# A change to a kernel

A Trainium2 kernel in raw Bass. Each change is traced through the code before it is run; then its result is given, and at the end why.

## The inputs

The reference program's inputs, by name, type and shape:

~~~text
x: float32 [4, 750, 128]
L0_tok_Wl: float32 [124, 128]
L0_tok_bl: float32 [124]
L0_tok_bias: float32 [128]
L0_tok_Wc: float32 [512, 128, 31]
L0_tok_bc: float32 [512]
L0_tok_W2: float32 [128, 512]
L0_tok_b2: float32 [128]
L0_attn_W_qkv: float32 [128, 192]
L0_attn_W_out: float32 [64, 128]
L0_attn_b_out: float32 [128]
L0_ffn_Wa: float32 [3, 160, 160]
L0_ffn_ba: float32 [3, 160]
L0_ffn_Ws: float32 [3, 160, 160]
L0_ffn_bs: float32 [3, 160]
L1_attn_k: float32 [8, 128, 60, 60]
L1_attn_v: float32 [8, 128, 60, 60]
L1_attn_w_qkvs: float32 [128, 128]
L1_attn_fc_w: float32 [128, 128]
L1_attn_fc_b: float32 [128]
L1_attn_gamma: float32 [128]
L1_attn_beta: float32 [128]
L1_ffn_router_w: float32 [64, 128]
L1_ffn_bias: float32 [64]
L1_ffn_shared_w_gate: float32 [2, 64, 128]
L1_ffn_shared_w_up: float32 [2, 64, 128]
L1_ffn_shared_w_down: float32 [2, 128, 64]
L1_ffn_w_gate: float32 [64, 64, 128]
L1_ffn_w_up: float32 [64, 64, 128]
L1_ffn_w_down: float32 [64, 128, 64]
~~~

## The kernel

This version passes the check below. Parts that the changes do not touch are left out, as marked.

~~~python
from contextlib import ExitStack, contextmanager
import numpy as np
import concourse.bass as bass
from concourse import mybir
F32 = mybir.dt.float32
F16 = mybir.dt.float16
ALU = mybir.AluOpType
ACT = mybir.ActivationFunctionType
AX = mybir.AxisListType.X
B, T_IN, C = 4, 750, 128
HEADS, TAPS = 4, 31
HID = 512
MC = HID // 128
# ... lines 14 to 16 left out
HALF = T // 2
# ... lines 18 to 20 left out
ROW = HEADS * WIN
NW = 8
GW = 4
TP = NW * WT
# ... lines 25 to 45 left out
W_SCALE = 256.0
# ... lines 47 to 49 left out
EV, OD = (TAPS + 1) // 2, TAPS // 2
XP = TP // 2
WPIECE = 2 * (EV // 2) * 128
DOWN, ATTN, MIX, MAX = "down", "attn", "mix", "max"
MIX_SPAN, ATTN_SPAN = (1, 43), (3, 48)
ATTN_STEPS = ([("stats", 0), ("norm", 0), ("transpose", 0), ("query", 0), ("value", 0), ("score", 0), ("turn", 0)]
              + [x for r in range(R - 1) for x in (("score", r + 1), ("weigh", r), ("turn", r + 1))]
# ... lines 57 to 64 left out
WEIGHTS_AT = {12 * (m - 1) + at: (what, 2 * m + half) for m in range(1, MC)
# ... lines 66 to 68 left out
QUARTERS = 3 * MC * 4
# ... lines 70 to 78 left out
    last = dict((k, at) for at, k in max_steps(B - 1))
# ... lines 80 to 89 left out
    for row, (first, last) in ((mix, MIX_SPAN), (down + attn, ATTN_SPAN)):
# ... lines 91 to 117 left out
PAIR_T = {x: n + 1 for n, x in enumerate([("query", 0)] + [x for r in range(R) for x in (("turn", r), ("weigh", r))]
# ... lines 119 to 122 left out
POST_STEPS = [("pe", "turn", 0, 1, 0), ("act", "turn", 0, 2, 1), ("pe", "turn", 1, 2, 1), ("act", "turn", 1, 3, 2),
# ... lines 124 to 127 left out
              ("dve", "beta", 1, 17, 30), ("dve", "add", 0, 18, 32), ("dve", "add", 1, 19, 35),
# ... lines 129 to 137 left out
END_STEPS = [("dve", "sum", 0, 0, 45), ("dve", "sum", 1, 0, 46), ("dve", "stats", 0, 0, 47), ("dve", "stats", 1, 0, 48),
             ("dve", "stats", 2, 0, 49), ("act", "norm", 0, 0, 51), ("act", "norm", 1, 0, 52), ("dve", "add", 0, 0, 53),
             ("dve", "add", 1, 0, 54), ("dve", "stats", 3, 0, 55), ("dve", "stats", 4, 0, 56),
# ... lines 141 to 148 left out
for row, at in ((0, 11), (1, 16), (2, 21), (3, 26)):
    SOLO_STEPS += [("pe", "score", row, at), ("dve", "score", row, at + 1), ("act", "score", row, at + 2),
                   ("pe", "turn", row, at + 2), ("act", "turn", row, at + 3), ("pe", "weigh", row, at + 3),
                   ("dve", "weigh", row, at + 4)]
for row, at in ((4, 31), (5, 38)):
    SOLO_STEPS += [("pe", "early", row, at), ("act", "early", row, at + 1), ("pe", "score", row, at + 1),
                   ("dve", "score", row, at + 2), ("act", "score", row, at + 3), ("pe", "front", row, at + 3),
                   ("act", "front", row, at + 4), ("pe", "turn", row, at + 4), ("act", "turn", row, at + 5),
# ... lines 157 to 166 left out
        last = n + 1 == B
# ... lines 168 to 183 left out
    def link(self, ins):
        ins.then_inc(self.sem, 1)
        self.n += 1
        self.eng.wait_ge(self.sem, self.base + self.n)
    @contextmanager
    def loop(self, first, end, per):
        before = self.base + self.n - first * per
# ... lines 191 to 198 left out
    def take(self, *shape, dtype=F32):
        n = int(np.prod(shape))
        words = n if dtype == F32 else (n + 1) // 2
        assert self.at + words <= self.words, (self.at + words, self.words)
        piece = self.tensor[:, self.at:self.at + words]
        self.at += words
        if dtype != F32:
            piece = piece.bitcast(dtype)[:, 0:n]
        if len(shape) == 2:
            piece = piece.rearrange("p (a b) -> p a b", a=shape[0])
        if len(shape) == 3:
            piece = piece.rearrange("p (a b c) -> p a b c", a=shape[0], b=shape[1])
        return piece
def tower(nc, d, out):
    ctx = ExitStack()
    with ctx:
# ... lines 215 to 226 left out
        before = sb("before", [P, P], F16)
        bc_sb = sb("bc_sb", [128, MC])
        tokb = sb("tokb", [128, 1])
        w2_sb = sb("w2_sb", [128, MC, C])
# ... lines 231 to 259 left out
        region_k = Region(sb("region_k", [128, 2 * KSET]), 2 * KSET)
        wc = [[region_k.take(MC, n, 128, dtype=F16) for _ in range(2)] for n in (EV, OD, EV)]
        ys = [[[region_k.take(XP, dtype=F16) for _ in range(2)] for _ in range(3)] for _ in range(2)]
        zz_at = region_k.at
        zz = region_k.take(MC, T)
# ... lines 265 to 271 left out
        region_k.at = 0
# ... lines 273 to 284 left out
        xsum = gates32[:, 2 * ROW:2 * ROW + XP]
        region_c = Region(sb("region_c", [128, REGION_C]), REGION_C)
# ... lines 287 to 289 left out
        wo_sb = region_c.take(128)[0:64]
        w1_sb = region_c.take(128)
        fc_sb = region_c.take(128)
        region_c.at = 0
        xn = region_c.take(R, C)[0:P]
        yT = region_c.take(T)
        qg = region_c.take(T)
        v0 = region_c.take(R, C)[0:P]
        pr = region_c.take(T)[0:P]
        prT = region_c.take(T)[0:P]
        at_c = region_c.at
        region_c.at = 0
        wc_f = [region_c.take(WPIECE) for _ in range(2)]
        region_c.at = 0
# ... lines 304 to 310 stand in the diff
        bandT = [gates32[0:WIN, 2 * ROW:2 * ROW + HEADS * WT]]
        wq_sb = region_c.take(128)[0:64]
        wk_sb = region_c.take(128)[0:64]
        wv_sb = region_c.take(128)[0:64]
        wo_sb = region_c.take(128)[0:64]
        w1_sb = region_c.take(128)
        fc_sb = region_c.take(128)
        keys_at = region_c.at - 6 * 128
        ytmp = region_c.take(TP)
        xt = ytmp
        mask = region_c.take(2, TAPS)[0:WT]
        wmx = region_c.take(GW * HEADS)[0:WT]
        wsum = region_c.take(GW * HEADS)[0:WT]
        wrs = region_c.take(GW * HEADS)[0:WT]
# ... lines 325 to 327 left out
        region_k.at = zz_at
# ... lines 329 to 332 left out
        region_c.at = keys_at
        kf = [region_c.take(CH) for _ in range(2)]
        region_c.at = keys_at + CH
        k16 = region_c.take(CH, dtype=F16)
        region_c.at = keys_at + 2 * CH
# ... lines 338 to 344 left out
        region_c.at = keys_at
        wf = [region_c.take(NSEQ * 128 // NWP) for _ in range(2)]
        region_c.at = 2 * T
# ... lines 348 to 361 left out
        region_c.at = 3 * T
# ... lines 363 to 366 left out
        prT_l = xn_l.rearrange("p r c -> p (r c)")[:, 0:T]
        yT_l, qg_l = (gates32[:, n * T:(n + 1) * T] for n in range(2))
        region_c.at = 0
        ac = [region_c.take(MT) for _ in range(SETS)]
        assert region_c.at <= 2 * T
        region_k.at = KSET
        out_cm = region_k.take(MT)
        sg = [region_k.take(MT) for _ in range(SETS)]
        a_hi = [region_k.take(MT, dtype=F16) for _ in range(SETS)]
        a_lo = [region_k.take(MT, dtype=F16) for _ in range(SETS)]
        fin = region_k.take(MT // P, C)[0:P]
        gt = [gates32[:, n * MT:(n + 1) * MT] for n in range(SETS)]
        gates_dram = nc.dram_tensor("gates_dram", [E, B * T], F32).ap()
        band_dram = nc.dram_tensor("band_dram", [WT, NW, HEADS * WIN], F32).ap()
# ... lines 381 to 387 stand in the diff
            shifted_logits logits_exp msk_ready gates_ready gate_turned gates_out
            gate_ps up_ps up_free silu_done a_ready a_hi_ready a_lo_ready down_done
            out_cm_ready out_ps fin_ready fin_out""".split()
        s = {n: sem(n) for n in names}
        s_written = [sem(f"band_written{u}") for u in range(2)]
        s_wc = [sem(f"wc_in{u}") for u in range(2)]
        s_band = [sem(f"band_in{u}") for u in range(NBAND)]
        s_kf = [sem(f"kf_in{u}") for u in range(2)]
        s_vf = [sem(f"vf_in{u}") for u in range(2)]
        s_wf = [sem(f"wf_in{u}") for u in range(2)]
        s_tail = sem("tail_in")
        s_gt = [sem(f"gates_in{u}") for u in range(SETS)]
        s_vt = [sem(f"v_turned{u}") for u in range(2)]
        s_vt_tail = sem("v_tail_turned")
        def bank(n, parts=128):
            return ps[0:parts, n]
# ... lines 404 to 413 left out
        def product_bank(b, m, p):
            return (MC * b + m + p) % 2
# ... lines 416 to 436 left out
        def _(sp):
# ... lines 438 to 461 left out
                        sp.dma_start(dst[:], d[name]).then_inc(s["const_in"], 16)
                    for n, name in enumerate(row_loads):
                        sp.dma_start(rows[:, n, :], d[name].partition_broadcast(P)).then_inc(s["const_in"], 16)
            sp.wait_ge(s["y_ready"], 3 * B)
            def turn(b, c):
                u = TURN[b, c] % 2
                sp.wait_ge(s["v_split"], DONE[b, c])
                sp.dma_start_transpose(v_hi[b % 2][:, 4 * c:4 * c + 4, 0:C], vt[u][:, 0]).then_inc(s_vt[u], 16)
                sp.dma_start_transpose(v_lo[b % 2][:, 4 * c:4 * c + 4, :], vt[u][:, 1]).then_inc(s_vt[u], 16)
            def turn_tail(b):
                sp.wait_ge(s["v_split"], DONE[b, "tail"])
                sp.dma_start_transpose(v_hi[b % 2][:, KT:KT + 1, 0:C], vt_tail[:, 0]).then_inc(s_vt_tail, 16)
                sp.dma_start_transpose(v_lo[b % 2][:, KT:KT + 1, :], vt_tail[:, 1]).then_inc(s_vt_tail, 16)
            turns = list(TURN)
            def turn_of(n):
                b, c = turns[n]
                if n == 0:
                    sp.wait_ge(s["prod_full"], 3 * MC * B - 1)
                if (b, c) == (1, 0):
                    sp.wait_ge(s["shared_full"], len(SHARED))
                turn(b, c)
                if c == 0:
                    turn_tail(b)
            for b, c in ITEMS:
                if c == "tail":
                    if b:
                        sp.wait_ge(s["klo_ready"], 2 + DONE[b - 1, "tail"])
                        sp.wait_ge(s["v_split"], DONE[b - 1, "tail"])
                    sp.dma_start(kf_tail, d["k"][b, :, KT * KW:]).then_inc(s_tail, 16)
                    sp.dma_start(vf_tail, d["v"][b, :, KT * KW:]).then_inc(s_tail, 16)
                    continue
                n = TURN[b, c]
                u, at = n % 2, slice(c * CH, (c + 1) * CH)
                if n >= 2:
                    sp.wait_ge(s["klo_ready"], 2 + DONE[turns[n - 2]])
# ... lines 497 to 536 left out
        def _(pool):
            g = nc.gpsimd
            for name, n in (("klo_ready", 2), ("mx_free", 1),
                            ("up_free", SETS), ("down_done", SETS), ("fin_out", 16)):
                if n:
                    pool.sem_inc(s[name], n)
            g.memset(xsum, 0.0).then_inc(s["zero_ready"], 1)
# ... lines 544 to 555 left out
            for n in range(2 * MC):
# ... lines 557 to 560 left out
                g.tensor_tensor(wc_s[n % 2], e, o, ALU.add).then_inc(s["wc_sum"], 1)
                if n + 2 < 2 * MC:
# ... lines 563 to 565 left out
            def power_of_variance(n):
# ... lines 567 to 569 left out
                own.link(g.tensor_tensor(vare[:], mv[:, :, 1], eps[:], ALU.add))
                own.link(g.tensor_tensor(rstd[:], vare[:], power[:], ALU.pow))
                own.link(g.tensor_tensor(nbias[:], mv[:, :, 0], rstd[:], ALU.mult))
                g.tensor_tensor(nbias[:], zero6[:], nbias[:], ALU.subtract).then_inc(s["rstd_ready"], 1)
            def ones_columns(n):
                g.memset(v_hi[n][:, :, C:C + 1], 1.0).then_inc(s["ones_columns"], 1)
# ... lines 576 to 599 left out
            pool.wait_ge(s["prod_full"], 3 * MC * B - 2)
            own.link(g.memset(vt_tail, 0.0))
            def split_tail(b):
                kh, kl = k_hi[b % 2], k_lo[b % 2]
                if b == 1:
                    pool.wait_ge(s["prod_full"], 3 * MC * B)
# ... lines 606 to 609 left out
                g.tensor_tensor(kl[:, KT * KW:], kf_tail, kh[:, KT * KW:], ALU.subtract
# ... lines 611 to 614 left out
                g.tensor_tensor(vt_tail[:, 1, 0:TAIL], vf_tail, vt_tail[:, 0, 0:TAIL], ALU.subtract
                                ).then_inc(s["v_split"], 1)
            def split(b, c):
# ... lines 618 to 624 left out
                elif n == 1:
                    pool.wait_ge(s["first_ps"], R * NCH + 1)
                pool.wait_ge(s["ones_ready"], 1)
                own.link(g.tensor_copy(kh[:, at], kf[u]))
                g.tensor_tensor(kl[:, at], kf[u], kh[:, at], ALU.subtract).then_inc(s["klo_ready"], 1)
                own.link(g.tensor_copy(vt[u][:, 0], vf[u]))
                g.tensor_tensor(vt[u][:, 1], vf[u], vt[u][:, 0], ALU.subtract).then_inc(s["v_split"], 1)
            for b, c in ITEMS:
                if c == "tail":
                    if b == 2:
                        power_of_variance(3 * (B - 1) + 2)
                    split_tail(b)
                    if b == 1:
                        ones_columns(1)
                    continue
                split(b, c)
                if (b, c) == (0, 0):
                    pool.wait_ge(s["prod_full"], 3 * MC * B - 1)
                    ones_columns(0)
                if (b, c) == (1, 1):
                    power_of_variance(3 * (B - 1) + 1)
                if (b, c) == (2, 0):
                    power_of_variance(3 * (B - 1) + 3)
                if b >= 2:
                    tiles = [t for e, what, k, t, _ in POST_STEPS if (e, what) == ("dve", "stats") and k % 3 == 2]
                    for n, t in enumerate(tiles):
                        if t // 4 == c:
                            power_of_variance(3 * B + 2 * (b - 2) + n + 1)
            for n in range(2):
                power_of_variance(3 * B + 2 * (B - 2) + n + 1)
            pool.wait_ge(s["acc_ps"], B - 1)
            for n in range(3 * NWP):
                part = slice((n % NWP) * (NSEQ * 128 // NWP), (n % NWP + 1) * (NSEQ * 128 // NWP))
                hi, lo = ((wg_hi, wg_lo), (wu_hi, wu_lo), (wd_hi, wd_lo))[n // NWP]
                pool.wait_ge(s_wf[n % 2], 16 * (n // 2 + 1))
                own.link(g.tensor_scalar(wf[n % 2], wf[n % 2], X_SCALE, None, ALU.mult))
                own.link(g.tensor_copy(hi[:, part], wf[n % 2]))
                g.tensor_tensor(lo[:, part], wf[n % 2], hi[:, part], ALU.subtract).then_inc(s["wf_done"], 1)
            def low_part(n, u):
                pool.wait_ge(s["a_hi_ready"], n + 1)
                g.tensor_tensor(a_lo[u], ac[u], a_hi[u], ALU.subtract).then_inc(s["a_lo_ready"], 1)
# ... lines 666 to 671 left out
        def _(act):
# ... lines 673 to 676 left out
            for n in range(2):
                act.dma_start(band_dram.rearrange("p i (a n) -> p i a n", a=2)[:, :, n],
                              xsum[0:WT, 0:ROW // 2].unsqueeze(1).broadcast_to((WT, NW, ROW // 2))
                              ).then_inc(s["zero_out"], 16)
            def mix(b, what, k):
# ... lines 682 to 688 left out
                elif what == "band":
                    turn, bk = shared(b, what, k)
                    act.wait_ge(s["shared_full"], turn)
                    a.activation(bandT[k % 2 * (b == 0)], bank(bk, WIN)[:, 0:HEADS * WT], ACT.Copy
                                 ).then_inc(s["act_read"], 1)
                elif what == "split":
                    act.wait_ge(s["ysum_ready"], b + 1)
                    y = ytmp.rearrange("p (n two) -> p n two", two=2)
                    for n, src in enumerate((y[:, :, 0], y[:, :, 1], xsum)):
                        a.activation(ys[b % 2][n][0], src, ACT.Copy).then_inc(s["y_hi_done"], 1)
                elif what == "high":
# ... lines 700 to 702 left out
                    a.activation(wc[0][0][:, k // 2, at:at + 8], e, ACT.Copy, scale=W_SCALE)
                    n = 8 - k % 2
                    a.activation(wc[1][0][:, k // 2, at:at + n], o[:, 0:n], ACT.Copy, scale=W_SCALE
                                 ).then_inc(s["wc_hi_ready"], 1)
                elif what == "sums":
                    act.wait_ge(s["wc_sum"], k + 1)
                    a.activation(wc[2][0][:, k // 2, 8 * (k % 2):8 * (k % 2) + 8], wc_s[k % 2], ACT.Copy, scale=W_SCALE
                                 ).then_inc(s["wc_sum_hi"], 1)
            def normalise(dst, src, n, rs=range(R)):
                act.wait_ge(s["rstd_ready"], n)
                for r in rs:
                    last = a.activation(dst[:, r, :], src[:, r, :], ACT.Identity, bias=nbias[:, r:r + 1],
                                        scale=rstd[:, r:r + 1])
                if R - 1 in rs:
                    last.then_inc(s["norm_done"], 1)
            def attn(b, what, k):
# ... lines 719 to 721 left out
                elif (what, k) in PAIR_S and what != "value":
# ... lines 723 to 730 left out
                    else:
                        act.wait_ge(s["s_full"], NS * b + PAIR_S[what, k])
                        last = a.activation(halves(yT), two(bk), ACT.Copy)
                    last.then_inc(s["s_free"], 1)
                elif (what, k) == ("query", 0):
                    act.wait_ge(s["t_full"], NT * b + PAIR_T[what, k])
                    a.activation(halves(qg), two(bk + 2), ACT.Copy).then_inc(s["t_free"], 1)
                elif (what, k) == ("query", 1):
                    act.wait_ge(s["t_full"], NT * b + PAIR_T[what, k])
                    a.activation(halves(q_hi[:, b, :]), two(bk + 2), ACT.Copy).then_inc(s["q_hi_done"], 1)
                elif what == "turn":
                    act.wait_ge(s["t_full"], NT * b + PAIR_T[what, k])
                    last = a.activation(prT[:, 0:min(k + 1, 3) * P], bank(bk + 2, P)[:, 0:min(k + 1, 3) * P], ACT.Copy)
                    if k >= 3:
# ... lines 745 to 752 stand in the diff
            def weight_products():
                act.wait_ge(s["wprod_ps"], 1)
                for n, (dst, scale) in enumerate(((g0, 64 ** -0.5), (m0, 1.0), (g1, C ** -0.5), (m1, 1.0))):
                    last = a.activation(dst[:], bank(6)[:, 128 * n:128 * (n + 1)], ACT.Copy, scale=scale)
                last.then_inc(s["wprod_sb"], 1)
            for b in range(B):
                for m, p, quarter, early, steps in layer_order(b):
                    if (b, m, p, quarter) == (0, 1, 0, 0):
                        weight_products()
                    if quarter == 3:
                        product_done(b, m, p)
                    for kind, at, what, k in steps:
                        if kind == MIX:
# ... lines 766 to 779 left out
            def solo(b, what, k):
# ... lines 781 to 798 left out
                if what == "x":
                    last = a.activation(yT_l[:, half], bank(5)[:, 0:HALF], ACT.Copy)
                elif what == "query":
                    last = a.activation(qg_l[:, half], bank(5)[:, 0:HALF], ACT.Copy)
                elif what == "value":
                    last = a.activation(v0_l[:, 3 * k:3 * k + 3, :].rearrange("p r c -> p (r c)"),
                                        bank(5, P)[:, 0:3 * C], ACT.Copy)
                elif what == "early":
                    last = a.activation(pr_l[:, 0:HALF], bank(5, P)[:, 0:HALF], ACT.Copy)
                elif what == "front":
                    last = a.activation(prT_l[:, 0:HALF], bank(5, P)[:, 0:HALF], ACT.Copy)
                elif k < 4:
                    last = a.activation(prT_l[:, 0:n1], bank(5, P)[:, 0:n1], ACT.Copy)
                else:
                    last = a.activation(prT_l[:, HALF:(k + 1) * P], bank(5, P)[:, 0:(k - 2) * P], ACT.Copy)
                last.then_inc(s["post_free"], 1)
            def end(b, what, k):
# ... lines 816 to 821 left out
                if what == "x":
                    a.activation(xnT[:, half], bank(5)[:, 0:HALF], ACT.Copy).then_inc(s["post_free"], 1)
                else:
                    a.activation(q_hi[:, b, half], bank(5)[:, 0:HALF], ACT.Copy).then_inc(s["q_hi_done"], 1)
            def post(b, what, k):
# ... lines 827 to 831 left out
                elif what == "turn":
                    act.wait_ge(s["post_full"], USE[POST, b, what, k])
                    a.activation(xnT[:, half], bank(bk)[:, 0:HALF], ACT.Copy).then_inc(s["post_free"], 1)
                elif what == "x":
                    act.wait_ge(s["post_full"], USE[POST, b, what, k])
                    a.activation(xnT[:, half], bank(bk)[:, 0:HALF], ACT.Copy)
                    a.activation(q_hi[:, b, half], bank(bk)[:, 0:HALF], ACT.Copy).then_inc(s["post_free"], 1)
# ... lines 839 to 841 left out
                elif what == "gates":
# ... lines 843 to 845 left out
                    a.activation(gate_t[:, half], bank(bk, E)[:, 0:HALF], ACT.Copy).then_inc(s["gate_turned"], 1)
                    act.wait_ge(s["gate_turned"], 2 * b + k + 1)
                    act.sem_inc(s["post_free"], 1)
                    if k == 1:
                        act.dma_start(gates_dram[:, b * T:(b + 1) * T], gate_t).then_inc(s["gates_out"], 16)
            for b in range(B):
# ... lines 852 to 866 left out
                for r in range(3, R):
                    o = (r - 3) * (C + 1)
                    last = a.activation(y0[:, r, :], ps[0:P, 7, o:o + C], ACT.Copy, scale=rden[:, r:r + 1])
                last.then_inc(s["acc_free"], 1)
            def silu(n, u):
                act.wait_ge(s["gate_ps"], n + 1)
                act.wait_ge(s["up_free"], n + 1)
                a.activation(sg[u], bank(2 * u)[:, 0:MT], ACT.Silu, scale=1 / X_SCALE).then_inc(s["silu_done"], 1)
            def high_part(n, u):
                act.wait_ge(s["a_ready"], n + 1)
                act.wait_ge(s["down_done"], n + 1)
                a.activation(a_hi[u], ac[u], ACT.Copy).then_inc(s["a_hi_ready"], 1)
            def chunk_done(c):
# ... lines 880 to 882 left out
                a.activation(out_cm, bank(sum_bank(c))[:, 0:MT], ACT.Copy, scale=1 / (A_SCALE * X_SCALE)
# ... lines 884 to 896 left out
        def _(dve):
# ... lines 898 to 900 left out
            def mix(b, what, k):
                if what == "logits":
                    turn, bk = shared(b, what, k)
                    dve.wait_ge(s["shared_full"], turn)
                    n = GW * HEADS * TAPS
                    own.link(v.tensor_tensor(taps[k].rearrange("p (j h) k -> p j (h k)", j=GW),
                                             bank(bk, WT)[:, 0:n].rearrange("p (j n) -> p j n", j=GW),
                                             bl_sb.unsqueeze(1).broadcast_to((WT, GW, HEADS * TAPS)), ALU.add))
                    dve.sem_inc(s["dve_read"], 1)
                    edge = taps[k][:, 0:HEADS] if k == 0 else taps[k][:, (GW - 1) * HEADS:]
                    own.link(v.tensor_tensor(edge, edge, mask[:, k:k + 1, :].broadcast_to((WT, HEADS, TAPS)),
                                             ALU.add))
                    own.link(v.tensor_reduce(wmx, taps[k], AX, ALU.max))
                    v.tensor_tensor(taps[k], taps[k], wmx.unsqueeze(2).broadcast_to((WT, GW * HEADS, TAPS)),
                                    ALU.subtract).then_inc(s["shifted"], 1)
                    dve.wait_ge(s["shifted"], 2 * b + k + 1)
                elif what == "taps":
                    dve.wait_ge(s["exp_done"], 2 * b + k + 1)
                    own.link(v.tensor_reduce(wsum, taps[k], AX, ALU.add))
                    own.link(v.reciprocal(wrs, wsum))
                    v.tensor_tensor(taps[k], taps[k], wrs.unsqueeze(2).broadcast_to((WT, GW * HEADS, TAPS)),
                                    ALU.mult).then_inc(s["w_ready"], 1)
                elif what == "apply":
                    turn, bk = shared(b, what, k)
                    dve.wait_ge(s["shared_full"], turn)
                    for g in range(HEADS):
                        lo, hi = g * 32, (g + 1) * 32
                        last = v.tensor_scalar(ytmp[lo:hi, k * WT:(k + 1) * WT], ps[lo:hi, bk, g * WT:(g + 1) * WT],
                                               tokb[lo:hi, :], None, ALU.add)
                    own.link(last)
                    dve.sem_inc(s["dve_read"], 1)
# ... lines 932 to 939 stand in the diff
                        v.tensor_tensor(ys[b % 2][n][1], src, ys[b % 2][n][0], ALU.subtract
                                        ).then_inc(s["y_ready"], 1)
                elif what == "low":
                    dve.wait_ge(s["wc_hi_ready"], k + 1)
                    e, o = taps_of(k)
                    for p, src in enumerate((e, o[:, 0:8 - k % 2])):
                        at = slice(8 * (k % 2), 8 * (k % 2) + src.shape[1])
                        last = v.scalar_tensor_tensor(
                            out=wc[p][1][:, k // 2, at].rearrange("p t c -> p (t c)"),
                            in0=src.rearrange("p t c -> p (t c)"), scalar=W_SCALE,
                            in1=wc[p][0][:, k // 2, at].rearrange("p t c -> p (t c)"),
                            op0=ALU.mult, op1=ALU.subtract)
                    last.then_inc(s["wc_lo_ready"], 1)
                elif what == "sums":
                    dve.wait_ge(s["wc_sum_hi"], k + 1)
                    at = slice(8 * (k % 2), 8 * (k % 2) + 8)
                    v.scalar_tensor_tensor(
                        out=wc[2][1][:, k // 2, at].rearrange("p t c -> p (t c)"),
                        in0=wc_s[k % 2].rearrange("p t c -> p (t c)"), scalar=W_SCALE,
                        in1=wc[2][0][:, k // 2, at].rearrange("p t c -> p (t c)"),
                        op0=ALU.mult, op1=ALU.subtract).then_inc(s["wc_ready"], 1)
            def selu(b, m, odd, z):
                n = 2 * (MC * b + m) + odd
                bias = bc_sb[:, m:m + 1]
                v.tensor_scalar(zn, z, bias, 0.0, ALU.add, ALU.min).then_inc(s["zneg_ready"], 1)
                own.link(v.tensor_scalar(z, z, bias, 0.0, ALU.add, ALU.max))
                dve.wait_ge(s["zexp_done"], n + 1)
                own.link(v.tensor_scalar(zn, zn, -1.0, SELU_SCALE * SELU_ALPHA, ALU.add, ALU.mult))
                v.scalar_tensor_tensor(out=zz[:, m, :].rearrange("p (n two) -> p n two", two=2)[:, :, odd], in0=z,
                                       scalar=SELU_SCALE, in1=zn, op0=ALU.mult, op1=ALU.add
# ... lines 970 to 992 stand in the diff
                own.link(v.tensor_tensor(h[:, b * R + 3 * k:b * R + 3 * k + 3, :],
                                         bank(bk, P)[:, 0:3 * C].rearrange("p (r c) -> p r c", c=C),
                                         rows[:, 0:1, :].broadcast_to((P, 3, C)), ALU.add))
                dve.sem_inc(s["dve_read"], 1)
            def statistics(src, n, parts=range(3)):
                for part in parts:
                    if part < 2:
                        for r in range(3 * part, 3 * part + 3):
                            last = v.bn_stats(stats[:, r, :], src[:, r, :])
                        if part == 1:
                            own.link(last)
                        continue
                    if n > 1:
                        dve.wait_ge(s["rstd_ready"], n - 1)
# ... lines 1007 to 1011 left out
            def attn(b, what, k):
# ... lines 1013 to 1021 left out
                elif what == "score":
                    dve.wait_ge(s["s_full"], NS * b + PAIR_S[what, k])
                    diag = bank(bk + k // 3, P)[:, (k % 3) * P:(k % 3 + 1) * P]
                    own.link(v.tensor_tensor(diag, diag, causal[:], ALU.add))
# ... lines 1026 to 1030 left out
                    dve.sem_inc(s["nmax_ready"], 1)
                elif what == "weigh":
                    own.link(v.tensor_reduce(den[:, k:k + 1], sums[:, k, 0:1 + k // 3], AX, ALU.add))
                    own.link(v.reciprocal(rden[:, k:k + 1], den[:, k:k + 1]))
                    dve.wait_ge(s["t_full"], NT * b + PAIR_T[what, k])
                    own.link(v.scalar_tensor_tensor(out=x[:, k, :], in0=bank(bk + 2, P)[:, 0:C],
                                                    scalar=rden[:, k:k + 1], in1=x[:, k, :],
                                                    op0=ALU.mult, op1=ALU.add))
                    dve.sem_inc(s["t_free"], 1)
                elif (what, k) == ("stats", 1):
                    own.link(v.tensor_tensor(x, x, rows[:, 1:2, :].broadcast_to((P, R, C)), ALU.add))
                    statistics(x, 3 * b + 2)
                elif (what, k) == ("stats", 2):
                    dve.wait_ge(s["norm_done"], 3 * b + 2)
                    own.link(v.tensor_tensor(x, x, xn, ALU.add))
                    statistics(x, 3 * b + 3)
                elif (what, k) == ("query", 1):
                    dve.wait_ge(s["q_hi_done"], b + 1)
                    own.link(v.tensor_tensor(halves(q_lo[:, b, :]), two(bk + 2), halves(q_hi[:, b, :]), ALU.subtract))
                    dve.sem_inc(s["t_free"], 1)
                    dve.sem_inc(s["q_done"], 1)
            def shifts(b):
# ... lines 1053 to 1055 left out
                for r in range(R):
                    last = v.tensor_scalar((shift[b % 2] if b else shift0)[:, r, :], ident[0:P, 0:P], nm[:, r:r + 1],
                                           None, ALU.mult)
# ... lines 1059 to 1091 left out
            def low_part(b, t, u, parts=KW):
                dve.wait_ge(s["exp_sum"], TILES * b + t + 1)
                v.tensor_tensor(halves(p_lo[u][0:parts]), two(2 * u, parts), halves(p_hi[u][0:parts]),
                                ALU.subtract).then_inc(s["lo_ready"], 1)
# ... lines 1096 to 1109 left out
            def solo(b, what, k):
# ... lines 1111 to 1113 left out
                elif what == "score":
# ... lines 1115 to 1117 left out
                    own.link(v.tensor_tensor(diag, diag, causal[:], ALU.add))
# ... lines 1119 to 1124 left out
                    dve.sem_inc(s["nmax_ready"], 1)
                else:
                    dve.wait_ge(s["post_full"], USE[SOLO, b, what, k])
                    own.link(v.tensor_reduce(den[:, k:k + 1], sums[:, k, 0:1 + k // 4], AX, ALU.add))
                    own.link(v.reciprocal(rden[:, k:k + 1], den[:, k:k + 1]))
                    own.link(v.scalar_tensor_tensor(out=x[:, k, :], in0=bank(5, P)[:, 0:C], scalar=rden[:, k:k + 1],
                                                    in1=x[:, k, :], op0=ALU.mult, op1=ALU.add))
                    dve.sem_inc(s["post_free"], 1)
            def end(b, what, k):
                x, y = h[:, b * R:(b + 1) * R, :], xres[:, b * R:(b + 1) * R, :]
                xh, yh = (z[:, 3 * (k % 2):3 * (k % 2) + 3, :] for z in (x, y))
                if what == "sum":
                    own.link(v.tensor_tensor(xh, xh, rows[:, 1:2, :].broadcast_to((P, 3, C)), ALU.add))
                elif what == "stats":
                    statistics(x, 3 * b + 2 + k // 3, (k % 3,))
                elif what == "add":
                    dve.wait_ge(s["norm_done"], 3 * b + 2)
                    own.link(v.tensor_tensor(xh, xh, yh, ALU.add))
                else:
                    half = slice(k * HALF, (k + 1) * HALF)
                    dve.wait_ge(s["q_hi_done"], b + k + 1)
                    own.link(v.tensor_tensor(q_lo[:, b, half], bank(5)[:, 0:HALF], q_hi[:, b, half], ALU.subtract))
                    dve.sem_inc(s["post_free"], 1)
                    dve.sem_inc(s["q_done"], 1)
            def post(b, what, k):
# ... lines 1150 to 1152 left out
                if what == "fc":
                    dve.wait_ge(s["post_full"], USE[POST, b, what, k])
                    part = x[:, 3 * k:3 * k + 3, :]
                    own.link(v.tensor_tensor(part, part, bank(bk, P)[:, 0:3 * C].rearrange("p (r c) -> p r c", c=C),
                                             ALU.add))
                    dve.sem_inc(s["post_free"], 1)
                elif what == "sum":
                    own.link(v.tensor_tensor(xh, xh, rows[:, 2:3, :].broadcast_to((P, 3, C)), ALU.add))
                elif what == "stats":
                    statistics(x if k < 3 else y, 3 * B + 2 * b + k // 3 + 1, (k % 3,))
                elif what in ("gamma", "beta"):
                    dve.wait_ge(s["norm_done"], 3 * B + 2 * b + 1)
                    n = 3 if what == "gamma" else 4
                    own.link(v.tensor_tensor(xh, xh, rows[:, n:n + 1, :].broadcast_to((P, 3, C)),
                                             ALU.mult if what == "gamma" else ALU.add))
                elif what == "add":
                    own.link(v.tensor_tensor(yh, yh, xh, ALU.add))
                elif what == "low":
                    half = slice(k * HALF, (k + 1) * HALF)
                    dve.wait_ge(s["post_free"], USE[POST, b, "x", k])
                    own.link(v.tensor_tensor(q_lo[:, b, half], xnT[:, half], q_hi[:, b, half], ALU.subtract))
                elif what == "logits":
# ... lines 1175 to 1177 left out
                    own.link(v.tensor_tensor(probs[:, :, 0:E], logits, den[:].unsqueeze(2).broadcast_to((P, R, E)),
                                             ALU.subtract))
                    dve.sem_inc(s["post_free"], 1)
                    dve.sem_inc(s["shifted_logits"], 1)
                    v.memset(probs[:, :, E:E + 2], -1.0)
                    v.memset(top6, -1.0)
                elif what == "exp":
                    dve.wait_ge(s["logits_exp"], b + 1)
                    own.link(v.tensor_reduce(den[:], probs[:, :, 0:E], AX, ALU.add))
                    own.link(v.reciprocal(rden[:], den[:]))
                    own.link(v.tensor_tensor(probs[:, :, 0:E], probs[:, :, 0:E],
                                             rden[:].unsqueeze(2).broadcast_to((P, R, E)), ALU.mult))
# ... lines 1190 to 1196 left out
                elif what == "choose":
# ... lines 1198 to 1201 left out
                    if k:
                        own.link(v.tensor_scalar(msk, rep[:, :, 0:E], -1.5, None, ALU.is_lt))
                        dve.sem_inc(s["msk_ready"], 1)
                elif what == "share":
                    own.link(v.tensor_reduce(den[:], top8[:, :, 0:TOPK], AX, ALU.add))
                    own.link(v.tensor_scalar(den[:], den[:], 1e-9, None, ALU.add))
                    own.link(v.reciprocal(rden[:], den[:]))
                    own.link(v.tensor_tensor(probs[:, :, 0:E], probs[:, :, 0:E], msk, ALU.mult))
                    own.link(v.tensor_tensor(probs[:, :, 0:E], probs[:, :, 0:E],
                                             rden[:].unsqueeze(2).broadcast_to((P, R, E)), ALU.mult))
                elif what == "place":
                    dve.wait_ge(s["post_full"], USE[POST, b, what, k])
                    own.link(v.tensor_tensor(slot[:, :, 0:E], bank(bk, P)[:, 0:R * E].rearrange("p (r e) -> p r e", e=E),
                                             carry[:].unsqueeze(1).broadcast_to((P, R, E)), ALU.add))
                    v.tensor_scalar(slot[:, :, 0:E], slot[:, :, 0:E], float(CAP), X_SCALE, ALU.is_lt, ALU.mult)
                    own.link(v.tensor_tensor(carry[:], carry[:], bank(bk, P)[:, R * E:R * E + E], ALU.add))
                    dve.sem_inc(s["post_free"], 1)
                elif (what, k) == ("gates", 0):
                    own.link(v.tensor_tensor(gate2, slot[:, :, 0:E], probs[:, :, 0:E], ALU.mult))
                    dve.sem_inc(s["gates_ready"], 1)
            for b in range(B):
# ... lines 1223 to 1245 left out
                dve.sem_inc(s["rden_ready"], 1)
                for r in range(3):
                    o = r * (C + 1)
                    last = v.tensor_scalar(y0[:, r, :], ps[0:P, 6, o:o + C], rden[:, r:r + 1], None, ALU.mult)
                last.then_inc(s["acc_free"], 1)
            def product(n, u, m, turn):
                gated = bank(2 * u + 1)[:, 0:MT]
                dve.wait_ge(s["up_ps"], n + 1)
                dve.wait_ge(s_gt[u], 32 * turn)
                v.scalar_tensor_tensor(out=gated, in0=gated, scalar=A_SCALE / X_SCALE ** 2, in1=gt[u],
                                       op0=ALU.mult, op1=ALU.mult).then_inc(s["gated_ready"], 1)
# ... lines 1257 to 1259 left out
                v.tensor_tensor(ac[u], sg[u], gated, ALU.mult).then_inc(s["a_ready"], 1)
                dve.wait_ge(s["a_ready"], n + 1)
                dve.sem_inc(s["up_free"], 1)
            def shared_product(n, u):
# ... lines 1264 to 1266 left out
                own.link(v.scalar_tensor_tensor(out=ac[u], in0=sg[u], scalar=A_SCALE * 0.5 / X_SCALE,
                                                in1=bank(2 * u + 1)[:, 0:MT], op0=ALU.mult, op1=ALU.mult))
                dve.sem_inc(s["up_free"], 1)
                dve.sem_inc(s["a_ready"], 1)
            def chunk_done(c):
                dve.wait_ge(s["out_ps"], c + 1)
                dve.wait_ge(s["fin_out"], 16 * (c + 1))
                own.link(v.tensor_tensor(fin, bank(turn_bank(c), P).rearrange("p (r c) -> p r c", c=C),
                                         h[:, c * (MT // P):(c + 1) * (MT // P), :], ALU.add))
                dve.sem_inc(s["fin_ready"], 1)
# ... lines 1277 to 1288 left out
        def _(pe):
# ... lines 1290 to 1314 left out
            def down(b, k):
                pe.wait_ge(s["z_ready"], 2 * MC * (b + 1))
                _, bk, left, _ = SHARED[DOWN, b, "h", k]
                pe.wait_ge(s[left[0]], left[1])
                for r in range(3):
                    t = (3 * k + r) * P
                    for m in range(MC):
                        last = mm(bank(bk, P)[:, r * C:(r + 1) * C], zz[:, m, t:t + P], w2_sb[:, m, :],
                                  start=(m == 0), stop=(m == MC - 1))
                last.then_inc(s["shared_full"], 1)
            def attn(b, what, k):
# ... lines 1326 to 1359 left out
                elif what == "turn":
# ... lines 1361 to 1369 left out
            def first_maximum(n):
                if n == 0:
                    pe.wait_ge(s["q_done"], 1)
                pe.wait_ge(s["k16_ready"], n // R + 1)
                slot, left = max_slot(n), slot_before(n)
                if left is not None:
                    pe.wait_ge(s["first_free"], left + 1)
                elif slot == 3:
                    pe.wait_ge(s["dve_read"], SHARED[DOWN, B - 2, "h", 1][3])
                q, keys = q_hi[:, 0, n % R * P:(n % R + 1) * P], k16[n // R % 2]
                if n == R * NCH:
                    for r in range(R):
                        last = mm(bank(3, P)[:, r * TAIL:(r + 1) * TAIL], q_hi[:, 0, r * P:(r + 1) * P],
                                  keys[:, 0:TAIL], start=True, stop=True)
                else:
# ... lines 1385 to 1405 stand in the diff
                            first_maximum(row)
                    mm(o, wh[:, m, j], xh[:, j:j + w], start=(j == 0), stop=False)
                    mm(o, wh[:, m, j], xl[:, j:j + w], start=False, stop=False)
                    last = mm(o, wl[:, m, j], xh[:, j:j + w], start=False, stop=(j == n - 1))
                if quarter == 3:
                    last.then_inc(s["prod_full"], 1)
                for row in early[1:]:
                    first_maximum(row)
            pe.wait_ge(s["mix_in"], MIX_IN)
            pe.wait_ge(s["ones_ready"], 1)
            for what, k in MIX_ALONE:
                mix(0, what, k)
            def weight_products():
                pe.wait_ge(s["const_in"], CONST_IN)
# ... lines 1420 to 1423 left out
            for b in range(B):
                for m, p, quarter, early, steps in layer_order(b):
# ... lines 1426 to 1428 left out
                    if b == 0 and (m, p, quarter) == (MC - 1, 2, 3):
# ... lines 1430 to 1439 left out
            def solo(b, what, k):
# ... lines 1441 to 1459 left out
                elif what in ("front", "turn"):
                    first = 3 if what == "turn" and k >= 4 else 0
# ... lines 1462 to 1482 left out
            def post(b, what, k):
# ... lines 1484 to 1487 left out
                if what == "turn":
# ... lines 1489 to 1557 left out
            def weigh(b, t, u, parts=KW, row=None):
# ... lines 1559 to 1569 left out
                if b == 0 and t == 0:
                    pe.wait_ge(s["ones_columns"], 1)
# ... lines 1572 to 1582 left out
                last.then_inc(s["pv_done"], 1)
            def zero_sums(start):
                for w in range(2):
                    last = mm(bank(6 + w, P)[:, 0:3 * (C + 1)], ones16[0:1, 0:P], zrow[:, 0:3 * (C + 1)],
                              start=start, stop=not start, skip_group_check=True)
                return last
            pe.wait_ge(s["s_free"], NS * (B - 1))
            pe.wait_ge(s["t_free"], NT * (B - 1))
            pe.wait_ge(s["q_done"], B - 1)
            for b in range(B):
                if b:
                    pe.wait_ge(s["klo_ready"], 2 + DONE[b, NCH - 1])
                    for n in (TURN[b, NCH - 2], TURN[b, NCH - 1]):
                        pe.wait_ge(s_vt[n % 2], 32 * (n // 2 + 1))
# ... lines 1597 to 1603 stand in the diff
                zero_sums(True)
                if b == 0:
# ... lines 1606 to 1612 stand in the diff
                if b + 1 < B:
                    prepare_tail(b + 1)
                def eight(i, last):
                    for t in range(8):
                        u = t // 4
                        first, second, third = (((i, u, 3 * (t // 2 % 2) + k) if b + 1 < B else None) for k in range(3))
                        early = first if t % 2 == 0 else None
                        if last and t == 7:
                            key_scores(b, KT, 0, TAIL)
                        else:
                            key_scores(b, 8 * i + t + 1, (t + 1) % 2, row=early)
                        if third and t % 2:
                            maximum_of(b + 1, *third)
                        weigh(b, 8 * i + t, t % 2, row=second if t % 2 == 0 else None)
# ... lines 1627 to 1633 left out
            def up(n):
# ... lines 1635 to 1638 left out
                for k, (wh, wl) in enumerate(((wg_hi, wg_lo), (wu_hi, wu_lo))):
                    o = bank(2 * u + k)[:, 0:MT]
                    mm(o, wh[:, bass.ds(sq * 128, 128)], xh, start=True, stop=False)
                    mm(o, wh[:, bass.ds(sq * 128, 128)], xl, start=False, stop=False)
                    last = mm(o, wl[:, bass.ds(sq * 128, 128)], xh, start=False, stop=True)
# ... lines 1644 to 1687 left out
def _pieces(w):
    w = w.reshape(MC, 128, C, TAPS).transpose(0, 2, 3, 1)
    out = np.zeros((2 * MC, C, WPIECE // 128, 128), w.dtype)
    for n in range(2 * MC):
# ... lines 1692 to 1694 left out
    return out.reshape(2 * MC, C, WPIECE)
def _laid_out(i):
# ... lines 1697 to 1701 left out
    d = {
# ... lines 1703 to 1708 left out
        "bc": f(np.asarray(i["L0_tok_bc"]).reshape(MC, 128).T),
        "W2T": f(np.asarray(i["L0_tok_W2"]).T.reshape(MC, 128, C).transpose(1, 0, 2)),
# ... lines 1711 to 1757 left out
~~~

## The check

Each version is built for the chip and then run in the instruction-level simulator with its race detector on. The run must end, and the outputs must be finite and agree with the reference within bounds. A version can fail by a data race, a semaphore race, a deadlock, NaN or inf, wrong values, a read of memory that it has not written, or a refusal by the build. The simulator fills memory that was never written with NaN and refuses most reads of bytes that still belong to an earlier tile.

## Change 1, to the kernel above

~~~diff
--- before.py
+++ after.py
@@ -304,7 +304,7 @@
         p_hi = [region_c.take(T, dtype=F16) for _ in range(2)]
         p_lo = [region_c.take(T, dtype=F16) for _ in range(2)]
         region_c.at = at_c
-        even_sb = region_c.take(HALF + 1)
+        even_sb = region_c.take(HALF)
         z_even = region_c.take(HALF)
         z_odd = region_c.take(HALF)
         zn = region_c.take(HALF)
@@ -381,7 +381,7 @@
         names = """mix_in const_in ones_ready warm_done gated_ready dve_own pool_own wprod_ps wprod_sb zero_ready zero_out
             x_in shifted exp_done w_ready ysum_ready y_hi_done y_ready
             shared_full act_read dve_read wc_hi_ready wc_lo_ready wc_sum wc_sum_hi wc_ready
-            prod_full prod_free zneg_ready zexp_done z_ready ones_columns
+            prod_full prod_free prod_copied zneg_ready zexp_done z_ready ones_columns
             s_full s_free t_full t_free nmax_ready norm_done var_ready rstd_ready q_hi_done q_done
             post_full post_free k16_in k16_ready first_ps first_free klo_ready v_split mx_ps mx_free shift_ready
             st_ps p_hi_ready exp_sum lo_ready pv_done acc_ps acc_free rden_ready wf_done
@@ -745,8 +745,17 @@
                         last = a.activation(prT[:, HALF:(k + 1) * P], bank(bk + 3, P)[:, 0:(k - 2) * P], ACT.Copy)
                     last.then_inc(s["t_free"], 1)
             def product_done(b, m, p):
+                n = 2 * (MC * b + m)
+                if p < 2:
+                    act.wait_ge(s["prod_full"], 3 * (MC * b + m) + p + 1)
+                    if n + p:
+                        act.wait_ge(s["prod_free"], n - 1 + 2 * p)
+                    if p and n:
+                        act.wait_ge(s["z_ready"], n)
+                    a.activation((even_sb, z_odd)[p], bank(product_bank(b, m, p))[:, 0:HALF], ACT.Copy,
+                                 scale=1 / W_SCALE).then_inc(s["prod_copied"], 1)
                 if p:
-                    act.wait_ge(s["zneg_ready"], 2 * (MC * b + m) + p)
+                    act.wait_ge(s["zneg_ready"], n + p)
                     a.activation(zn, zn, ACT.Exp).then_inc(s["zexp_done"], 1)
             for what, k in MIX_ALONE:
                 mix(0, what, k)
@@ -932,8 +941,9 @@
                 elif what == "split":
                     own.link(v.memset(ytmp[:, T_IN:TP], 0.0))
                     y = ytmp.rearrange("p (n two) -> p n two", two=2)
-                    own.link(v.tensor_tensor(xsum[:, 0:XP - 1], y[:, 0:XP - 1, 1], y[:, 1:XP, 0], ALU.add))
+                    v.tensor_tensor(xsum[:, 0:XP - 1], y[:, 1:XP, 0], y[:, 0:XP - 1, 1], ALU.subtract)
                     own.link(v.tensor_copy(xsum[:, XP - 1:XP], y[:, XP - 1:XP, 1]))
+                    own.link(v.tensor_tensor(y[:, :, 0], y[:, :, 0], y[:, :, 1], ALU.subtract))
                     dve.sem_inc(s["ysum_ready"], 1)
                     for n, src in enumerate((y[:, :, 0], y[:, :, 1], xsum)):
                         dve.wait_ge(s["y_hi_done"], 3 * b + n + 1)
@@ -970,23 +980,15 @@
                                        ).then_inc(s["z_ready"], 1)
                 dve.wait_ge(s["z_ready"], n + 1)
             def product_done(b, m, p):
-                bk = product_bank(b, m, p)
-                dve.wait_ge(s["prod_full"], 3 * (MC * b + m) + p + 1)
                 if p == 0:
-                    own.link(v.tensor_scalar(even_sb, bank(bk)[:, 0:HALF + 1], 1 / W_SCALE, None, ALU.mult))
-                    dve.sem_inc(s["prod_free"], 1)
-                elif p == 1:
-                    v.scalar_tensor_tensor(out=z_even, in0=bank(bk)[:, 0:HALF], scalar=1 / W_SCALE,
-                                           in1=even_sb[:, 0:HALF], op0=ALU.mult, op1=ALU.add)
-                    own.link(v.scalar_tensor_tensor(out=z_odd, in0=bank(bk)[:, 0:HALF], scalar=-1 / W_SCALE,
-                                                    in1=even_sb[:, 1:HALF + 1], op0=ALU.mult, op1=ALU.subtract))
-                    dve.sem_inc(s["prod_free"], 1)
-                    selu(b, m, 0, z_even)
-                else:
-                    own.link(v.scalar_tensor_tensor(out=z_odd, in0=bank(bk)[:, 0:HALF], scalar=1 / W_SCALE,
-                                                    in1=z_odd, op0=ALU.mult, op1=ALU.add))
-                    dve.sem_inc(s["prod_free"], 1)
-                    selu(b, m, 1, z_odd)
+                    return
+                n, z = MC * b + m, (z_even, z_odd)[p - 1]
+                dve.wait_ge(s["prod_full"], 3 * n + p + 1)
+                dve.wait_ge(s["prod_copied"], 2 * n + p)
+                own.link(v.scalar_tensor_tensor(out=z, in0=bank(product_bank(b, m, p))[:, 0:HALF], scalar=1 / W_SCALE,
+                                                in1=(even_sb, z_odd)[p - 1], op0=ALU.mult, op1=ALU.add))
+                dve.sem_inc(s["prod_free"], 1)
+                selu(b, m, p - 1, z)
             def down(b, k):
                 turn, bk = shared(b, "h", k, DOWN)
                 dve.wait_ge(s["shared_full"], turn)
@@ -1385,21 +1387,25 @@
                     last = mm(bank(slot, P), q, keys, start=True, stop=True)
                 last.then_inc(s["first_ps"], 1)
             def conv(b, m, p, quarter, early):
-                n = (EV, OD, EV)[p]
+                n = (EV, EV, OD)[p]
                 if quarter == 0:
                     turn = 3 * (MC * b + m) + p
                     if turn >= 2:
-                        pe.wait_ge(s["prod_free"], turn - 1)
+                        done, last = (turn - 2) // 3, (turn - 2) % 3
+                        if last < 2:
+                            pe.wait_ge(s["prod_copied"], 2 * done + last + 1)
+                        if last:
+                            pe.wait_ge(s["prod_free"], 2 * done + last)
                     if m == 0:
                         pe.wait_ge(s["y_ready"], 3 * b + p + 1)
                     if b == 0 and p == 0:
                         pe.wait_ge(s["wc_lo_ready"], 2 * (m + 1))
-                    if b == 0 and p == 2:
+                    if b == 0 and p == 1:
                         pe.wait_ge(s["wc_ready"], 2 * (m + 1))
-                w = HALF + (p == 0)
+                w = HALF
                 o = bank(product_bank(b, m, p))[:, 0:w]
                 xh, xl = ys[b % 2][p]
-                wh, wl = wc[p]
+                wh, wl = wc[(0, 2, 1)[p]]
                 for j in range(4 * quarter, min(4 * quarter + 4, n)):
                     if j % 4 == 2:
                         for row in early[:1]:
@@ -1597,7 +1603,7 @@
                     pe.wait_ge(s_vt_tail, 32 * (b + 1))
                     pe.wait_ge(s["ones_columns"], 2)
                 else:
-                    pe.wait_ge(s["prod_free"], 3 * MC * B)
+                    pe.wait_ge(s["prod_free"], 2 * MC * B)
                 key_scores(b, 0, 0)
                 if b:
                     pe.wait_ge(s["acc_free"], 2 * b)
@@ -1606,7 +1612,7 @@
                     pe.wait_ge(s["first_free"], R * NCH + 1)
                     for k in range(2):
                         down(B - 1, k)
-                    pe.wait_ge(s["prod_free"], 3 * MC * B)
+                    pe.wait_ge(s["prod_free"], 2 * MC * B)
                     pe.wait_ge(s["dve_read"], SHARED[DOWN, B - 1, "h", 1][3])
                 if b + 2 == B:
                     pe.wait_ge(s["q_done"], B + 1)
~~~

### Trace

1. Hunks in order.
 - `even_sb` loses one word, so `z_even`, `z_odd` and `zn` after it in region_c move down one word.
 - A semaphore `prod_copied` is added.
 - ACT `product_done` now copies products 0 and 1 from PSUM into `even_sb` and `z_odd`.
 - DVE "split" makes `xsum` a difference and rewrites the even half of `ytmp` in place.
 - DVE `product_done` has one `scalar_tensor_tensor` for p=1 and one for p=2; p=0 returns.
 - PE `conv`: tap counts become (EV, EV, OD), weights `wc[(0, 2, 1)[p]]`, width HALF, new bank-release waits, and the `wc_ready` wait moves to p=1.
 - Two waits on `prod_free` go from 3*MC*B to 2*MC*B.

2. Algebra. Let E and O be the even and odd taps, a[n] the even samples and c[n] the odd ones. Product 0 is E*(a-c), product 1 is (E+O)*c, and product 2 is O*(a[n+1]-c[n]). DVE p=1 gives product 1 + product 0 = E*a + O*c, the even output. DVE p=2 gives product 2 + product 1 = E*c[n] + O*a[n+1], the odd output. Both are right. The `tensor_tensor` order is in0=`y[:, 1:XP, 0]`, in1=`y[:, 0:XP - 1, 1]` with subtract, so its sign is right.

3. Edges. EV=16, OD=15. `prT_l` cut to T, six rows and 31 taps on 750 samples fit T=720, HALF=360 (T's own line is left out). The 16-tap products read up to column 359+15=374 and product 2 reads up to 373. Outputs 718 and 719 need samples 748 and 749, which are columns 374. No column beyond XP is read.

4. Split order on DVE. The `xsum` subtract is unlinked, the copy after it is linked, then the in-place subtract is linked. Could the in-place write overtake the first read of `y[:, 1:XP, 0]`? The Trainium skill's page on TensorE gives VectorE a strict FIFO queue, and the wait on the linked copy stands between them. The copy writes only column XP-1 and reads the odd half. `ysum_ready` follows the last link, so ACT and the low-part subtraction both see the new even half.

5. PSUM reads by two engines. Product banks are (n+p)%2 with n = MC*b+m. For n=0, p=1, DVE waits for `prod_full` 2 and `prod_copied` 1, reads the bank, then increments `prod_free` to 1. ACT p=1 has its own n=0 and waits for `prod_free` 0-1+2=1, so it reads bank 1 only after DVE. For group 5, DVE waits for `prod_copied` 11 and raises `prod_free` to 11; ACT waits for 10-1+2=11. For group 15 both figures are 31. The two reads never meet.

6. PE release. Turn 2 has done=0, last=0: `prod_copied` 1. Turn 3 has last=1: `prod_copied` 2 and `prod_free` 1. Turn 4 has last=2: `prod_free` 2. Turn 47 has turn-2=45, done=15, last=0: `prod_copied` 31. Each turn waits for every reader of its bank. The final total of `prod_free` is 2*16=32=2*MC*B, so the two edited waits are met exactly.

7. SBUF reuse by ACT. `even_sb` for group n is rewritten after `prod_free` 2n-1, the previous p=1 read. `z_odd` is rewritten after `z_ready` 2n, the end of the previous odd selu. DVE p=2 waits for `prod_copied` 2n+2, and the copy into `z_odd` makes that increment. The hazards on these buffers are closed.

8. Cycle question. ACT p=1 needs DVE's `prod_free` before the Exp, while DVE raises it before `selu`, and DVE needs only the p=0 copy before that. `zneg_ready` 2n+1 and `zexp_done` 2n+1 then pair up. No cycle appears in the printed lines; `layer_order` is left out.

9. `wc_ready` at p=1. For b=0, m=0 it waits for 2, the sums for that m, and `wc_lo_ready` was already waited for at p=0, covering both E and O pieces. DVE must now finish the sums one product earlier. The schedule placing them is left out, so whether that is early enough cannot be told there.

10. Legality and space. The new ACT copy reads PSUM and writes fp32 SBUF. The DVE form has one PSUM tensor and one SBUF tensor. `even_sb` in region_c shrinks by one word. Nothing objects.

11. Changing which weights are read last also changes when their memory is free. The allocation is still `wc = [[... take(MC, n, 128, F16) ...] for n in (EV, OD, EV)]` from the start of region_k. An EV piece is 4*16*128/2=4096 words, an OD piece 3840. So `wc[0]` occupies words 0 to 8191, `wc[1]` 8192 to 15871, `wc[2]` 15872 to 24063. With XP=376, `ys` adds 12*188=2256 and `zz` 2880, up to 29200. The region holds 2*KSET, so the assert in `take` needs KSET of at least 14600.

12. The same words also hold the key and value sets; the takes are left out. `out_cm` starting at KSET and the region size 2*KSET indicate that set 0 lies in [0, KSET) and set 1 above it. Set 0 would therefore cover `wc[0]` and most of `wc[1]`, with little or none of `wc[2]`.

13. The release waits fit this. Pool writes `ones_columns(0)`, column C of `v_hi[0]`, after `pool.wait_ge(s["prod_full"], 3 * MC * B - 1)`. SP starts its transposes into `v_hi[0]` and `v_lo[0]` after the same value. Only set 1 waits for 3*MC*B (`if b == 1`). At 47 the last p=0 and p=1 are done. Formerly those had read `wc[0]` and `wc[1]`, leaving only `wc[2]` live.

14. Now product 47, p=2, reads `wc[1]`, while p=1 read `wc[2]`. At `prod_full` 47, PE still has up to 15 taps times three matmuls reading `wc[1][..][:, 3, j]`. m=3 of `wc[1]` hi is words 11072 to 12031, and of lo 14912 to 15871. A set of four near-equal arrays (k_hi, k_lo, v_hi, v_lo) in at least 14600 words gives about 3650 each: v_hi near 7300 to 10950, v_lo near 10950 to 14600 or more. `v_lo[0]` thus lies over the live hi weights, and a longer set brings `v_hi[0]` over them too.

15. Does another wait order those writes after product 47? `turn_of(0)` shows only `prod_full` 47, and `turn` adds `v_split`, a Pool count on the key and value pieces. `pool.wait_ge(s["prod_full"], 3 * MC * B)` belongs to b == 1. PE's `prod_free` wait holds PE, not SP or Pool. None of the printed lines closes it.

16. Weighing: algebra, PSUM banks and the new counters hold. The unedited release points at 3*MC*B-1 were set for the old order of weights. The SP transpose writes (and possibly Pool's ones) into set 0 are unordered with PE's last reads of `wc[1]`. The exact offsets of set 0 are unseen, which leaves some doubt. The forecast is a data race in SBUF, ahead of any wrong value it might cause.

Verdict before the run: it fails with a data race (chance of passing: 17 in 100).

### Result

The version failed with a data race.

~~~text
RaceCondition: Single-core race (core 0)
WRITE(region_k) without proper synchronization with prior op READ(region_k) which is PE instruction #2775, but this WRITE is only synchronized with PE instructions through #2773.
Prior Instruction I-13863 :  PE Matmult out=[dt.float32@ps_set+512:[[4096, 128], [1, 360]]] in=[dt.float16@region_k_set+52352:[[59808, 128], [1, 360]], dt.float16@region_k_set+22144:[[59808, 128], [1, 128]]] start_tensor_calc=False stop_tensor_calc=False tile_size=(128, 128) tile_position=(0, 0) 
Current Instruction I-1451 :  PL Memset wait:S[prod_full]>=47 out=[dt.float16@region_k_set+14528:[[59808, 128], [144, 57]]] mode=Const constant=15360  update:S[ones_columns]++1
~~~

## Trying a fix

Steps 13 to 15 found it: Pool's `ones_columns` Memset at `prod_full` 47 writes elements 14528 to 22592; the matmul's weights start at 22144, word 11072, in `wc[1]`. The last-read weights must lie outside set 0; placing them last keeps every release point.

~~~diff
--- before.py
+++ after.py
@@ -259,5 +259,6 @@
         REGION_C = 9136
         region_k = Region(sb("region_k", [128, 2 * KSET]), 2 * KSET)
-        wc = [[region_k.take(MC, n, 128, dtype=F16) for _ in range(2)] for n in (EV, OD, EV)]
+        wc = [[region_k.take(MC, n, 128, dtype=F16) for _ in range(2)] for n in (EV, EV, OD)]
+        wc = [wc[0], wc[2], wc[1]]
         ys = [[[region_k.take(XP, dtype=F16) for _ in range(2)] for _ in range(3)] for _ in range(2)]
         zz_at = region_k.at
~~~

The odd taps keep the name `wc[1]` but occupy words 16384 to 24063, beyond set 0, which likely ends at 14952. The sums take 8192 to 16383 and are free at 47. The total is unchanged, and the buffer still read after 47 lies inside the words of the kernel's former one. No count or wait changes. What remains is a hidden fault in left-out lines: the one-word shift in region_c or another use of `prod_free`. Chance of passing: 86 in 100.

The patched version passed the check.

The run confirms that with the odd taps at words 16384 to 24063 the check finds no race; the patched version was not run on a chip. The patch cures the fault and gives up no overlap. "must lie outside set 0" is too strong: raising the two `3 * MC * B - 1` waits, in `turn_of` and before `ones_columns(0)`, would order the writes instead. That SP's transposes raced too is likely, but no run names them.

## Why change 1 failed

Where a wait for a count alone hands memory on, every reader of that memory must have finished by that count. `prod_full` 47 proves products 0 to 46 finished, not product 47, the last with p=2.

Before the change p=2 read `wc[2]`. It starts at word 15872, above KSET = 59808/4 = 14952, where set 0 ends as far as the printed lines show, so 47 was enough.

The message requires the write to be synchronised with the earlier read. The Trainium skill's architecture page says engines run independently and unsynchronised access to the same memory is a real hazard. A chip could therefore load overwritten weights (not run).

The trace in hindsight. Steps 13 to 15 decided it, naming both SP's transposes and Pool's ones column; the message names the latter. The patched version moves the last-read weights away from both.

Step 11, "With XP=376": the message gives 384. The matmul's other input, word 26176, lies 2112 = 11*192 words past 24064, where `ys` starts. So `ys` takes 2304 words and the total is 29248, a KSET of at least 14624, not "at least 14600".

Step 14, "v_hi near 7300 to 10950": v_hi[0] starts at word 7200 and its 57 rows of 72 words run to 11303, so it covers live weights. The four near-equal arrays were only an approximation; the remark that a longer set brings `v_hi[0]` over them holds.

Steps 12 and 14 guessed set 0's layout from left-out takes. The result settles the KSET boundary and the `v_hi[0]` overlap. Step 9's doubt about `wc_ready` is eased by the passing run.

To carry over. When a change alters which step reads a buffer last, recheck every unedited wait that frees that memory for later data, including those on other engines, against the new last reader of each buffer.
